# A change to a kernel

A Trainium2 kernel in raw Bass. Each change is traced through the code before it is run; then its result is given, and at the end why.

## The inputs

From the reference program:

~~~python
kernel_name = 'mk_adj_preln_d1_adj_r2_5dbf74'
_drawn_inputs = setup_inputs
def setup_inputs(seed: int=0):
    np.random.seed(seed)
    _w = jnp.asarray
    def _rec_inputs():
        import jax
        import jax.numpy as jnp
        _gk = jax.random.key(seed)
        x = 7.22e-05 + 1 * jax.random.normal(jax.random.fold_in(_gk, 1), (32, 256, 256), jnp.float32)
        _a = jax.random.bernoulli(jax.random.fold_in(_gk, 2), 0.0625, (256, 256))
        _a = jnp.logical_or(_a, jnp.swapaxes(_a, -1, -2))
        _a = jnp.logical_or(_a, jnp.eye(256, dtype=bool))
        _af = _a.astype(jnp.float32)
        _af = _af * jax.random.uniform(jax.random.fold_in(_gk, 3), (256, 256), jnp.float32, 0.05, 0.00390622)
        adj = _af
        return (x, adj)
    x, adj = _rec_inputs()
    def _L0_gnn_setup():
        import jax, jax.numpy as jnp
        import numpy as np
        B, N, D, T = (64, 128, 256, 3)
        def _lin(v, W, b):
            return jnp.einsum('...i,oi->...o', v, W) + b
        key = jax.random.key(seed)
        ks = jax.random.split(key, 12)
        s2 = 1.0 / np.sqrt(2 * D)
        s1 = 1.0 / np.sqrt(D)
        return {'x': jax.random.normal(ks[0], (B, N, D), jnp.float32), 'in_mat': jax.random.uniform(ks[1], (N, N), jnp.float32) / N, 'out_mat': jax.random.uniform(ks[2], (N, N), jnp.float32) / N, 'w3_w': jax.random.normal(ks[3], (D, 2 * D), jnp.float32) * s2, 'w3_b': jnp.zeros((D,), jnp.float32), 'u3_w': jax.random.normal(ks[4], (D, D), jnp.float32) * s1, 'u3_b': jnp.zeros((D,), jnp.float32), 'w4_w': jax.random.normal(ks[5], (D, 2 * D), jnp.float32) * s2, 'w4_b': jnp.zeros((D,), jnp.float32), 'w5_w': jax.random.normal(ks[6], (D, 2 * D), jnp.float32) * s2, 'w5_b': jnp.zeros((D,), jnp.float32), 'u5_w': jax.random.normal(ks[7], (D, D), jnp.float32) * s1, 'u5_b': jnp.zeros((D,), jnp.float32)}
    _L0_gnn_all = _L0_gnn_setup()
    _L0_gnn_in = {k: v for k, v in _L0_gnn_all.items() if k in ('w3_w', 'w3_b', 'u3_w', 'u3_b', 'w4_w', 'w4_b', 'w5_w', 'w5_b', 'u5_w', 'u5_b')}
    del _L0_gnn_all
    return {'x': x, 'adj': adj, 'L0_gnn_w3_w': _L0_gnn_in['w3_w'], 'L0_gnn_w3_b': _L0_gnn_in['w3_b'], 'L0_gnn_u3_w': _L0_gnn_in['u3_w'], 'L0_gnn_u3_b': _L0_gnn_in['u3_b'], 'L0_gnn_w4_w': _L0_gnn_in['w4_w'], 'L0_gnn_w4_b': _L0_gnn_in['w4_b'], 'L0_gnn_w5_w': _L0_gnn_in['w5_w'], 'L0_gnn_w5_b': _L0_gnn_in['w5_b'], 'L0_gnn_u5_w': _L0_gnn_in['u5_w'], 'L0_gnn_u5_b': _L0_gnn_in['u5_b']}
def setup_inputs(seed=0):
    import zlib
    import numpy as np
    out = dict(_drawn_inputs(seed))
    spreads = {'L0_gnn_w3_b': (0.0, 0.417),
     'L0_gnn_u3_b': (0.0, 0.345),
     'L0_gnn_w4_b': (0.0, 0.8),
     'L0_gnn_w5_b': (0.0, 0.1),
     'L0_gnn_u5_b': (0.0, 0.1)}
    factors = {}
    for name, (base, spread) in spreads.items():
        noise = np.random.default_rng([zlib.crc32(name.encode()), seed]).standard_normal(out[name].shape)
        drawn = base * np.exp(spread * noise) if base else spread * noise
        out[name] = jnp.asarray(drawn.astype(out[name].dtype))
    for name, factor in factors.items():
        out[name] = (out[name] * factor).astype(out[name].dtype)
    return out
~~~

## The kernel

This version passes the check below. Parts that the changes do not touch are left out, as marked.

~~~python
from contextlib import ExitStack
import concourse.bass as bass
from concourse import mybir
F32 = mybir.dt.float32
F32R = mybir.dt.float32r
ALU = mybir.AluOpType
ACT = mybir.ActivationFunctionType
P = 128
EPS = 1e-5
STEPS = 3
STREAMS = 2
QD = 4
QP = 32
def gated_graph_network(nc, x, adj, w3_w, w3_b, u3_w, u3_b, w4_w, w4_b, w5_w, w5_b, u5_w, u5_b, out):
    B, N, D = x.shape
    KC = D // P
    NC = N // P
    GB = 2
    COLS = GB * N
    RC = GB * NC
    GROUPS = B // GB
    ROUNDS = GROUPS // STREAMS
    TPR = STEPS * STREAMS
    RUN = RC * KC * QP
    TURN = 16
    SPILL = 16 * QD
    assert KC == 2 and NC == 2 and COLS == 512 and GROUPS % STREAMS == 0 and STREAMS == 2 and RUN == 256
    x_groups = x.rearrange("(g b) (c p) d -> g p b c d", b=GB, p=P)
# ... lines 29 to 31 left out
    with ExitStack() as ctx:
        def sb(name, shape, dt=F32):
            return ctx.enter_context(nc.sbuf_tensor(name, shape, dt))
        def sem(name):
            return ctx.enter_context(nc.semaphore(name))
        def per_stream(name, shape, dt=F32):
            return [sb(f"{name}{s}", shape, dt) for s in range(STREAMS)]
        MATS = ("adj", "u3", "w4", "w3", "w5", "u5")
# ... lines 40 to 45 stand in the diff
        identity = sb("identity", [P, P])
        bias_cols = sb("bias_cols", [P, 5, KC])
        gate_bias = sb("gate_bias", [P, 4, KC])
        table_warm = sb("table_warm", [P, 1])
# ... lines 50 to 55 stand in the diff
        mean_var = per_stream("mean_var", [P, RC, 2])
        var_eps = per_stream("var_eps", [P, RC])
        inv_std = per_stream("inv_std", [P, RC])
        mean_scaled = per_stream("mean_scaled", [P, RC])
        shift = per_stream("shift", [P, RC])
        h0_rows = per_stream("h0_rows", [P, RC, D])
# ... lines 62 to 65 left out
        nat_hi = per_stream("nat_hi", [P, RC, D], F32R)
        nat_lo = per_stream("nat_lo", [P, RC, D], F32R)
        h_t = per_stream("h_t", [P, KC, COLS])
        state_hi = per_stream("state_hi", [P, KC, COLS], F32R)
        state_lo = per_stream("state_lo", [P, KC, COLS], F32R)
        shared = sb("shared", [P, KC, COLS])
        z_gate = sb("z_gate", [P, KC, COLS])
        not_z = sb("not_z", [P, KC, COLS])
        kept_h = sb("kept_h", [P, KC, COLS])
        agg_hi = sb("agg_hi", [P, KC, COLS], F32R)
        agg_lo = sb("agg_lo", [P, KC, COLS], F32R)
        r_gate = sb("r_gate", [P, KC, COLS])
        rh_hi = sb("rh_hi", [P, KC, COLS], F32R)
        rh_lo = sb("rh_lo", [P, KC, COLS], F32R)
        cand = sb("cand", [P, KC, COLS])
        def bank_pair(name):
            return [ctx.enter_context(nc.psum_tensor(f"{name}{c}", [P, 512], F32)) for c in range(2)]
        agg_ps = bank_pair("agg_ps")
        z_ps = bank_pair("z_ps")
        r_ps = bank_pair("r_ps")
        cand_ps = bank_pair("cand_ps")
# ... lines 87 to 92 stand in the diff
        blank_set = sem("blank_set")
        identity_set = sem("identity_set")
        folded_sum = sem("folded_sum")
        mat_turned = sem("mat_turned")
# ... lines 97 to 102 stand in the diff
        ln_scale_done = sem("ln_scale_done")
        h0_done = sem("h0_done")
        h0_turned = sem("h0_turned")
        h0_t_saved = sem("h0_t_saved")
        h0_blocks_done = sem("h0_blocks_done")
        h0_landed = sem("h0_landed")
        out_done = sem("out_done")
        shared_mm = sem("shared_mm")
        agg_mm = sem("agg_mm")
        z_mm = sem("z_mm")
        r_mm = sem("r_mm")
        cand_mm = sem("cand_mm")
        turned_mm = sem("turned_mm")
        shared_saved = sem("shared_saved")
        agg_hi_done = sem("agg_hi_done")
        agg_lo_done = sem("agg_lo_done")
        z_done = sem("z_done")
        r_pre_done = sem("r_pre_done")
        r_done = sem("r_done")
        rh_done = sem("rh_done")
        rh_hi_done = sem("rh_hi_done")
        rh_lo_done = sem("rh_lo_done")
        cand_done = sem("cand_done")
        kept_done = sem("kept_done")
        z_cand_done = sem("z_cand_done")
# ... lines 128 to 132 left out
        state_hi_done = sem("state_hi_done")
        state_lo_done = sem("state_lo_done")
        nat_hi_done = sem("nat_hi_done")
        nat_lo_done = sem("nat_lo_done")
        def count(q, c):
            return 2 * q + (c + 1)
# ... lines 139 to 145 stand in the diff
                    slot(TPR * i + j, j, i, False, True)
            for j in range(STREAMS, TPR):
                slot(TPR * (ROUNDS - 1) + j, j, ROUNDS - 1, False, False)
        LAST = TPR * ROUNDS - 1
# ... lines 150 to 156 stand in the diff
            return h0_t[s][:].rearrange("p m (r k i) -> p k r m i", r=RC, k=KC)[:, c]
        def landed_rows(b):
            return h_rows[:].rearrange("p a (r f) -> p r a f", r=RC)[:, NC * b:NC * (b + 1)]
        def in_order(ap):
            return ap.rearrange("p r (a f) -> p r a f", a=QD)
        block = ctx.enter_context(nc.Block())
        @block.sync
        def _(sp):
            def load_x(g, s):
                sp.dma_start(x_in[s][:].rearrange("p (b c) d -> p b c d", b=GB),
                             x_groups[g]).then_inc(x_loaded[s], 16)
            def load_mat(m):
# ... lines 169 to 182 stand in the diff
                    sp.dma_start(h_scratch[:, :, a].rearrange("m i e -> i m e"),
                                 h_blocks[QP * a:QP * (a + 1)]).then_inc(h_spilled, 16)
                sp.wait_ge(h_spilled, SPILL * (p + 1))
                sp.dma_start(h_rows[:].rearrange("p a e -> p (a e)"),
                             h_scratch.rearrange("m i a e -> (m i) (a e)")).then_inc(h_landed, 16)
            def turn_first(u, s):
                sp.wait_ge(h0_blocks_done, KC * u)
                for m in range(QD):
                    sp.dma_start(h0_scratch[:, :, m].rearrange("a i e -> i a e"),
                                 h0_blocks[QP * m:QP * (m + 1)]).then_inc(h0_spilled, 16)
                sp.wait_ge(h0_spilled, SPILL * u)
                sp.dma_start(h0_t[s][:].rearrange("p m e -> p (m e)"),
# ... lines 195 to 200 stand in the diff
                sp.dma_start(x_out[s][:].rearrange("p (b c) d -> p b c d", b=GB),
                             x_groups[u]).then_inc(residual_loaded[s], 16)
            def store(u, s):
                sp.wait_ge(out_done, 2 * u + 2)
                sp.dma_start(out_groups[u], x_out[s][:].rearrange("p (b c) d -> p b c d", b=GB)
                             ).then_inc(stored[s], 16)
            def slot(q, j, i, first, more):
                back, back_t = place(j - 1)
                last_step = back_t == STEPS - 1
                if j == 2 and more:
                    for s in range(STREAMS):
# ... lines 212 to 225 stand in the diff
                sp.dma_start(out_groups[GROUPS - 1][:, b], x_out[1][:, NC * b:NC * (b + 1)]
                             ).then_inc(stored[1], 16)
            sp.wait_ge(stored[0], 16 * ROUNDS + 16)
            sp.wait_ge(stored[1], 16 * ROUNDS + 32)
        @block.gpsimd
        def _(pool):
            nc.gpsimd.memset(identity[:], 0.0).then_inc(consts_set, 1)
            nc.gpsimd.memset(eps_tile[:], EPS).then_inc(consts_set, 1)
            nc.gpsimd.memset(minus_half[:], -0.5).then_inc(consts_set, 1)
            nc.gpsimd.memset(minus_one[:], -1.0).then_inc(consts_set, 1)
# ... lines 236 to 265 stand in the diff
                ins.then_inc(h0_done, 1)
            def first_rows_hi(u, s):
                act.wait_ge(h0_done, u + 1)
                for b in range(GB):
                    part = slice(NC * b, NC * (b + 1))
                    nc.scalar.activation(nat_hi[s][:, part], h0_rows[s][:, part], ACT.Copy).then_inc(nat_hi_done, 1)
            def first_state_hi(s):
                for c in range(KC):
                    nc.scalar.activation(by_quadrant(state_hi[s][:, c]), first_state(s, c),
                                         ACT.Copy).then_inc(state_hi_done, 1)
            def update_cand(p):
                for c in range(KC):
# ... lines 278 to 318 stand in the diff
                    act.wait_ge(h_landed, TURN * q)
# ... lines 320 to 348 stand in the diff
        def _(dve):
            nc.vector.memset(table_warm[:], 0.0).then_inc(blank_set, 1)
            def layernorm_stats(s, loads):
                dve.wait_ge(x_loaded[s], 16 * loads)
                for rc in range(RC):
                    ins = nc.vector.bn_stats(stats[s][:, rc], x_in[s][:, rc])
                ins.then_inc(stats_done, 1)
            def layernorm_mean_var(s):
                for rc in range(RC):
                    ins = nc.vector.bn_aggr(mean_var[s][:, rc], stats[s][:, rc])
                ins.then_inc(mean_var_done, 1)
            def first_blocks(u, s):
                dve.wait_ge(h0_done, u + 1)
                for k in range(KC):
                    nc.vector.transpose(h0_blocks[:].rearrange("p a (r k i) -> p k r a i", r=RC, k=KC)[:, k],
                                        h0_rows[s][:].rearrange("p r (a j k) -> p k r a j", a=QD, k=KC)[:, k]
                                        ).then_inc(h0_blocks_done, 1)
            def first_rows_lo(q, s):
                for b in range(GB):
                    dve.wait_ge(nat_hi_done, count(q, b))
                    part = slice(NC * b, NC * (b + 1))
                    nc.vector.tensor_tensor(nat_lo[s][:, part], h0_rows[s][:, part],
                                            nat_hi[s][:, part].bitcast(F32), ALU.subtract).then_inc(nat_lo_done, 1)
            def first_state_lo(q, s):
                for c in range(KC):
                    dve.wait_ge(state_hi_done, count(q, c))
                    nc.vector.tensor_tensor(by_quadrant(state_lo[s][:, c]), first_state(s, c),
                                            by_quadrant(state_hi[s][:, c].bitcast(F32)),
                                            ALU.subtract).then_inc(state_lo_done, 1)
            def update(p, s):
                for c in range(KC):
                    dve.wait_ge(cand_done, count(p, c))
                    nc.vector.tensor_tensor(cand[:, c], z_gate[:, c], cand[:, c], ALU.mult).then_inc(z_cand_done, 1)
                    dve.wait_ge(kept_done, count(p, c))
                    dve.wait_ge(z_cand_done, count(p, c))
                    nc.vector.tensor_tensor(h_t[s][:, c], kept_h[:, c], cand[:, c], ALU.add).then_inc(h_done, 1)
            def blocks_of_h(p, s):
                for c in range(KC):
# ... lines 387 to 429 stand in the diff
                    first_rows_lo(q + 1, back)
                if not last_step:
                    for b in range(GB):
                        dve.wait_ge(nat_hi_done, count(q + 1, b))
# ... lines 434 to 443 stand in the diff
                    for b in range(GB):
                        mine = in_order(x_out[back][:, NC * b:NC * (b + 1)])
# ... lines 446 to 486 stand in the diff
            for b in range(GB):
                dve.wait_ge(turned_mm, b + 1)
                mine = x_out[1][:, NC * b:NC * (b + 1)].rearrange("p c (f k) -> p c k f", k=KC)
                nc.vector.tensor_tensor(mine, agg_ps[b][:].rearrange("p (c k f) -> p c k f", c=NC, k=KC), mine,
                                        ALU.add).then_inc(out_done, 1)
        @block.tensor
        def _(pe):
# ... lines 494 to 507 left out
            def waits(signal, q, o):
                return lambda k: pe.wait_ge(signal, count(q, k)) if o == 0 else None
            def wait_whole(signal, q, o):
                return lambda k: pe.wait_ge(signal, whole(q)) if o == 0 and k == 0 else None
            def aggregate(q, s):
                for d in range(KC):
                    cols_d = slice(P * d, P * (d + 1))
                    for b in range(GB):
# ... lines 516 to 522 left out
                        for c in range(NC):
                            rc = NC * b + c
                            mm = pe.matmul(dst, nat_lo[s][:, rc, cols_d], hi["adj"][:, c], start=False,
                                           stop=c == NC - 1)
                    mm.then_inc(agg_mm, 1)
            def close_cand(p):
# ... lines 529 to 567 stand in the diff
                    pe.wait_ge(folded_sum, folded.index(m) + 1)
                else:
                    pe.wait_ge(mat_loaded[m], 16)
                for k in range(2):
                    for o in range(2):
                        if m in on_state:
                            part = rows[m][:, o, 0:D].rearrange("p (f c) -> p c f", c=KC)[:, k]
                        else:
                            part = rows[m][:, o, P * k:P * (k + 1)]
# ... lines 577 to 595 stand in the diff
                pe.wait_ge(h_done, count(LAST, k))
                for b in range(GB):
                    for c in range(NC):
                        at = D * c + P * k
                        mm = pe.transpose(agg_ps[b][:, at:at + P],
                                          h_t[STREAMS - 1][:, k, N * b + P * c:N * b + P * (c + 1)], identity[:])
                    if k == KC - 1:
                        mm.then_inc(turned_mm, 1)
# ... lines 604 to 620 left out
~~~

## The check

Each version is built for the chip and then run in the instruction-level simulator with its race detector on. The run must end, and the outputs must be finite and agree with the reference within bounds. A version can fail by a data race, a semaphore race, a deadlock, NaN or inf, wrong values, a read of memory that it has not written, or a refusal by the build. The simulator fills memory that was never written with NaN and refuses most reads of bytes that still belong to an earlier tile.

## Change 1, to the kernel above

~~~diff
--- before.py
+++ after.py
@@ -40,6 +40,7 @@
         sources = {"adj": adj, "u3": u3_w, "w3": w3_w, "w4": w4_w, "w5": w5_w, "u5": u5_w}
         folded = ("w4", "w3", "w5")
         on_state = ("u3", "u5")
+        WARM_TURNS = 12
         rows = {m: sb(f"rows_{m}", [P, 2, sources[m].shape[1]]) for m in MATS}
         hi = {m: sb(f"{m}_hi", [P, 2, 256], F32R) for m in MATS}
         lo = {m: sb(f"{m}_lo", [P, 2, 256], F32R) for m in MATS}
@@ -50,6 +51,7 @@
         eps_tile = sb("eps_tile", [P, RC])
         minus_half = sb("minus_half", [P, RC])
         minus_one = sb("minus_one", [P, RC])
+        centred = sb("centred", [P, RC, D])
         x_in = per_stream("x_in", [P, RC, D])
         x_out = per_stream("x_out", [P, RC, D])
         stats = per_stream("stats", [P, RC, 6])
@@ -87,6 +89,7 @@
         mat_loaded = {m: sem(f"{m}_loaded") for m in MATS}
         bias_loaded = sem("bias_loaded")
         x_loaded = [sem(f"x_loaded{s}") for s in range(STREAMS)]
+        first_x_loaded = [sem(f"first_x_loaded{b}") for b in range(GB)]
         residual_loaded = [sem(f"residual_loaded{s}") for s in range(STREAMS)]
         stored = [sem(f"stored{s}") for s in range(STREAMS)]
         consts_set = sem("consts_set")
@@ -97,6 +100,12 @@
         mat_hi_set = sem("mat_hi_set")
         mat_lo_set = sem("mat_lo_set")
         bias_set = sem("bias_set")
+        first_stats_done = sem("first_stats_done")
+        first_mean_var_done = sem("first_mean_var_done")
+        first_inv_std_done = sem("first_inv_std_done")
+        first_scale_done = sem("first_scale_done")
+        first_nat_hi_done = sem("first_nat_hi_done")
+        centred_done = sem("centred_done")
         stats_done = sem("stats_done")
         mean_var_done = sem("mean_var_done")
         ln_chain = sem("ln_chain")
@@ -139,7 +148,6 @@
         def whole(q):
             return q + 1
         def run_slots(slot, engine):
-            slot(0, 0, -1, True, True)
             slot(1, 1, 0, False, True)
             with nc.Fori(0, ROUNDS - 1, engines=(engine.engine,), hint_back_edge=True) as i:
                 for j in range(STREAMS, TPR + STREAMS):
@@ -150,7 +158,7 @@
         def place(j):
             return j % STREAMS, (j // STREAMS) % STEPS
         def prep_bank(n):
-            return (*z_ps, *r_ps, *cand_ps)[n]
+            return (*z_ps, *r_ps, *agg_ps)[n]
         def by_quadrant(ap):
             return ap.rearrange("p (r m i) -> p r m i", r=RC, m=QD)
         def first_state(s, c):
@@ -169,14 +177,13 @@
                 sp.dma_start(rows[m][:], sources[m].rearrange("(p c) k -> p c k", c=2)).then_inc(mat_loaded[m], 16)
             for s in range(STREAMS):
                 sp.sem_inc(stored[s], 16)
-            load_x(0, 0)
-            load_mat("u3")
+            for b in range(GB):
+                sp.dma_start(x_in[0][:, NC * b:NC * (b + 1)], x_groups[0][:, b]).then_inc(first_x_loaded[b], 16)
+            load_mat("w4")
+            load_x(1, 1)
             load_mat("w3")
             for n, b in enumerate((w3_b, u3_b, w4_b, w5_b, u5_b)):
                 sp.dma_start(bias_cols[:, n], b.rearrange("(p c) -> p c", c=KC)).then_inc(bias_loaded, 16)
-            load_x(1, 1)
-            load_mat("w5")
-            load_mat("u5")
             def turn_rows(p):
                 sp.wait_ge(h_blocks_done, count(p, KC - 1))
                 for a in range(QD):
@@ -195,6 +202,7 @@
                              h0_scratch.rearrange("a i m e -> (a i) (m e)")).then_inc(h0_landed, 16)
             def refill(u, s):
                 sp.wait_ge(h0_done, u - 1)
+                sp.wait_ge(nat_hi_done, GB)
                 load_x(u, s)
             def load_residual(u, s, i):
                 sp.wait_ge(stored[s], 16 * i + 16)
@@ -212,14 +220,12 @@
                         refill(STREAMS * i + (STREAMS + s), s)
                 if j in (3, 4):
                     load_residual(STREAMS * i + (j - 3), j - 3, i)
-                if not first:
-                    turn_rows(q - 1)
+                turn_rows(q - 1)
                 if j in (4, 5) and more:
                     turn_first(STREAMS * i + (STREAMS + j - 4), j - 4)
-                if first:
-                    turn_first(1, 1)
-                if last_step and not first:
+                if last_step:
                     store(STREAMS * i + back, back)
+            turn_first(1, 1)
             run_slots(slot, sp)
             for b in range(GB):
                 sp.wait_ge(out_done, 2 * (GROUPS - 1) + b + 1)
@@ -236,30 +242,52 @@
             pool.wait_ge(consts_set, 4)
             nc.gpsimd.affine_select(out=identity[:], in_=identity[:], compare_op=ALU.not_equal, fill=1.0,
                                     base=0, pattern=[[-1, P]], channel_multiplier=1).then_inc(identity_set, 1)
-            def ln_scale(u, s):
-                pool.wait_ge(mean_var_done, u + 1)
+            def fold(m):
+                pool.wait_ge(mat_loaded[m], 16)
+                nc.gpsimd.tensor_tensor(rows[m][:, :, 0:D], rows[m][:, :, 0:D], rows[m][:, :, D:2 * D],
+                                        ALU.add).then_inc(folded_sum, 1)
+            def sum_biases():
+                pool.wait_ge(bias_loaded, 80)
+                for gate, (a, b) in enumerate(((0, 1), (2, 1), (3, 4))):
+                    nc.gpsimd.tensor_tensor(gate_bias[:, gate], bias_cols[:, a], bias_cols[:, b],
+                                            ALU.add).then_inc(bias_set, 1)
+                pool.wait_ge(bias_set, 3)
+                nc.gpsimd.tensor_tensor(gate_bias[:, 3], gate_bias[:, 0], minus_one[:, 0:KC],
+                                        ALU.mult).then_inc(bias_set, 1)
+            def ln_scale(n, s):
+                pool.wait_ge(mean_var_done, n + 1)
                 nc.gpsimd.tensor_tensor(var_eps[s][:], mean_var[s][:, :, 1], eps_tile[:], ALU.add).then_inc(ln_chain, 1)
-                pool.wait_ge(ln_chain, 3 * u + 1)
+                pool.wait_ge(ln_chain, 3 * n + 1)
                 nc.gpsimd.tensor_tensor(inv_std[s][:], var_eps[s][:], minus_half[:], ALU.pow).then_inc(ln_chain, 1)
-                pool.wait_ge(ln_chain, 3 * u + 2)
+                pool.wait_ge(ln_chain, 3 * n + 2)
                 nc.gpsimd.tensor_tensor(mean_scaled[s][:], mean_var[s][:, :, 0], inv_std[s][:],
                                         ALU.mult).then_inc(ln_chain, 1)
-                pool.wait_ge(ln_chain, 3 * u + 3)
+                pool.wait_ge(ln_chain, 3 * n + 3)
                 nc.gpsimd.tensor_tensor(shift[s][:], mean_scaled[s][:], minus_one[:],
                                         ALU.mult).then_inc(ln_scale_done, 1)
-            for s in range(STREAMS):
-                ln_scale(s, s)
-            with pool.Fori(1, ROUNDS) as i:
+            def first_inv_std(n, s, part):
+                pool.wait_ge(first_mean_var_done, n)
+                span = slice(part[0], part[-1] + 1)
+                nc.gpsimd.tensor_scalar(inv_std[s][:, span], mean_var[s][:, span, 1], EPS, -0.5, ALU.add,
+                                        ALU.pow).then_inc(first_inv_std_done, 1)
+            for b in range(GB):
+                first_inv_std(b + 1, 0, range(NC * b, NC * (b + 1)))
+            for m in folded:
+                fold(m)
+            first_inv_std(GB + 1, 1, range(RC))
+            sum_biases()
+            with pool.Fori(0, ROUNDS - 1) as i:
                 for s in range(STREAMS):
                     ln_scale(STREAMS * i + s, s)
         @block.scalar
         def _(act):
             act.dma_start(rows["adj"][:], adj.rearrange("(c p) k -> p c k", p=P)).then_inc(mat_loaded["adj"], 16)
-            act.dma_start(rows["w4"][:], w4_w.rearrange("(p c) k -> p c k", c=2)).then_inc(mat_loaded["w4"], 16)
+            act.dma_start(rows["u3"][:], u3_w.rearrange("(p c) k -> p c k", c=2)).then_inc(mat_loaded["u3"], 16)
             act.wait_ge(blank_set, 1)
             nc.scalar.activation(table_warm[:], table_warm[:], ACT.Sigmoid)
-            def normalise(u, s):
-                act.wait_ge(ln_scale_done, u + 1)
+            act.dma_start(rows["w5"][:], w5_w.rearrange("(p c) k -> p c k", c=2)).then_inc(mat_loaded["w5"], 16)
+            act.dma_start(rows["u5"][:], u5_w.rearrange("(p c) k -> p c k", c=2)).then_inc(mat_loaded["u5"], 16)
+            def normalise(s):
                 for rc in range(RC):
                     ins = nc.scalar.activation(h0_rows[s][:, rc], x_in[s][:, rc], ACT.Relu,
                                                bias=shift[s][:, rc:rc + 1], scale=inv_std[s][:, rc:rc + 1])
@@ -278,41 +306,43 @@
                     act.wait_ge(cand_mm, count(p, c))
                     nc.scalar.activation(cand[:, c], cand_ps[c][:], ACT.Tanh,
                                          bias=gate_bias[:, 2, c:c + 1]).then_inc(cand_done, 1)
+            def save_agg_hi(q):
+                for c in range(KC):
+                    act.wait_ge(agg_mm, count(q, c))
+                    nc.scalar.activation(agg_hi[:, c], agg_ps[c][:], ACT.Copy).then_inc(agg_hi_done, 1)
+            def save_shared(q):
+                for c in range(KC):
+                    act.wait_ge(shared_mm, count(q, c))
+                    nc.scalar.activation(shared[:, c], z_ps[c][:], ACT.Copy).then_inc(shared_saved, 1)
+            def reset(q):
+                for c in range(KC):
+                    act.wait_ge(r_pre_done, count(q, c))
+                    nc.scalar.activation(r_gate[:, c], r_gate[:, c], ACT.Sigmoid,
+                                         bias=gate_bias[:, 1, c:c + 1]).then_inc(r_done, 1)
+                for c in range(KC):
+                    act.wait_ge(rh_done, count(q, c))
+                    nc.scalar.activation(rh_hi[:, c], r_gate[:, c], ACT.Copy).then_inc(rh_hi_done, 1)
+            def z_sigmoids(q, c):
+                act.wait_ge(z_mm, count(q, c))
+                nc.scalar.activation(z_gate[:, c], z_ps[c][:], ACT.Sigmoid, bias=gate_bias[:, 0, c:c + 1])
+                nc.scalar.activation(not_z[:, c], z_ps[c][:], ACT.Sigmoid, scale=-1.0,
+                                     bias=gate_bias[:, 3, c:c + 1]).then_inc(z_done, 1)
             def slot(q, j, i, first, more):
                 s, t = place(j)
                 back, back_t = place(j - 1)
                 last_step = back_t == STEPS - 1
                 u_next = STREAMS * i + (STREAMS + back)
-                if not first:
-                    update_cand(q - 1)
-                for c in range(KC):
-                    act.wait_ge(agg_mm, count(q, c))
-                    nc.scalar.activation(agg_hi[:, c], agg_ps[c][:], ACT.Copy).then_inc(agg_hi_done, 1)
-                if first:
-                    normalise(1, 1)
+                update_cand(q - 1)
+                save_agg_hi(q)
                 if not last_step:
                     for c in range(KC):
                         act.wait_ge(h_done, count(q - 1, c))
                         nc.scalar.activation(state_hi[back][:, c], h_t[back][:, c], ACT.Copy).then_inc(state_hi_done, 1)
-                for c in range(KC):
-                    act.wait_ge(shared_mm, count(q, c))
-                    nc.scalar.activation(shared[:, c], z_ps[c][:], ACT.Copy).then_inc(shared_saved, 1)
-                for c in range(KC):
-                    act.wait_ge(r_pre_done, count(q, c))
-                    nc.scalar.activation(r_gate[:, c], r_gate[:, c], ACT.Sigmoid,
-                                         bias=gate_bias[:, 1, c:c + 1]).then_inc(r_done, 1)
-                for c in range(KC):
-                    act.wait_ge(rh_done, count(q, c))
-                    nc.scalar.activation(rh_hi[:, c], r_gate[:, c], ACT.Copy).then_inc(rh_hi_done, 1)
-                def z_sigmoids(c):
-                    act.wait_ge(z_mm, count(q, c))
-                    nc.scalar.activation(z_gate[:, c], z_ps[c][:], ACT.Sigmoid, bias=gate_bias[:, 0, c:c + 1])
-                    nc.scalar.activation(not_z[:, c], z_ps[c][:], ACT.Sigmoid, scale=-1.0,
-                                         bias=gate_bias[:, 3, c:c + 1]).then_inc(z_done, 1)
-                if not first:
-                    act.wait_ge(kept_done, count(q - 1, KC - 1))
-                    act.wait_ge(z_cand_done, count(q - 1, KC - 1))
-                z_sigmoids(0)
+                save_shared(q)
+                reset(q)
+                act.wait_ge(kept_done, count(q - 1, KC - 1))
+                act.wait_ge(z_cand_done, count(q - 1, KC - 1))
+                z_sigmoids(q, 0)
                 if last_step and more:
                     first_rows_hi(u_next, back)
                 if not last_step:
@@ -320,29 +350,49 @@
                     for b in range(GB):
                         nc.scalar.activation(in_order(nat_hi[back][:, NC * b:NC * (b + 1)]), landed_rows(b),
                                              ACT.Copy).then_inc(nat_hi_done, 1)
-                z_sigmoids(1)
+                z_sigmoids(q, 1)
                 if last_step and more:
                     act.wait_ge(h0_landed, TURN * u_next)
                     first_state_hi(back)
                 if more and j in (STEPS, STEPS + 1):
-                    normalise(STREAMS * i + (STREAMS + j - STEPS), j - STEPS)
+                    act.wait_ge(ln_scale_done, STREAMS * i + (1 + j - STEPS))
+                    normalise(j - STEPS)
             def mat_hi(n):
                 act.wait_ge(mat_turned, n + 1)
                 nc.scalar.activation(hi[MATS[n]][:].rearrange("p k o -> p (k o)"), prep_bank(n)[:],
                                      ACT.Copy).then_inc(mat_hi_set, 1)
+            def first_nat_hi(b):
+                act.wait_ge(first_scale_done, b + 1)
+                for c in range(NC):
+                    rc = NC * b + c
+                    nc.scalar.activation(nat_hi[0][:, rc], x_in[0][:, rc], ACT.Relu, bias=shift[0][:, rc:rc + 1],
+                                         scale=inv_std[0][:, rc:rc + 1]
+                                         ).then_inc(nat_hi_done if c == NC - 1 else first_nat_hi_done, 1)
             mat_hi(0)
+            first_nat_hi(0)
             mat_hi(1)
-            normalise(0, 0)
-            first_rows_hi(0, 0)
+            first_nat_hi(1)
             mat_hi(2)
             for c in range(KC):
                 act.wait_ge(h0_turned, c + 1)
-                nc.scalar.activation(first_state(0, c), by_quadrant(agg_ps[c][:]), ACT.Copy).then_inc(h0_t_saved, 1)
-            act.wait_ge(h0_t_saved, 2)
-            first_state_hi(0)
-            for n in range(3, len(MATS)):
-                mat_hi(n)
+                nc.scalar.activation(state_hi[0][:, c], cand_ps[c][:], ACT.Relu).then_inc(state_hi_done, 1)
+            save_agg_hi(0)
+            mat_hi(3)
+            save_shared(0)
+            mat_hi(4)
+            for c in range(KC):
+                act.wait_ge(state_lo_done, c + 1)
+                nc.scalar.activation(first_state(0, c), by_quadrant(cand_ps[c][:]), ACT.Relu).then_inc(h0_t_saved, 1)
+            mat_hi(5)
+            act.wait_ge(first_scale_done, GB + 1)
+            normalise(1)
             act.wait_ge(bias_set, 4)
+            reset(0)
+            z_sigmoids(0, 0)
+            first_rows_hi(1, 1)
+            z_sigmoids(0, 1)
+            act.wait_ge(h0_landed, TURN)
+            first_state_hi(1)
             run_slots(slot, act)
             update_cand(LAST)
         @block.vector
@@ -387,43 +437,53 @@
                     dve.wait_ge(h_done, count(p, c))
                     nc.vector.transpose(h_blocks[:].rearrange("p m (r j k) -> p k r m j", r=RC, k=KC)[:, c],
                                         by_quadrant(h_t[s][:, c])).then_inc(h_blocks_done, 1)
+            def save_agg_lo(q):
+                for c in range(KC):
+                    dve.wait_ge(agg_hi_done, count(q, c))
+                    nc.vector.tensor_tensor(agg_lo[:, c], agg_ps[c][:], agg_hi[:, c].bitcast(F32),
+                                            ALU.subtract).then_inc(agg_lo_done, 1)
+            def r_sums(q):
+                for c in range(KC):
+                    dve.wait_ge(r_mm, count(q, c))
+                    dve.wait_ge(shared_saved, count(q, c))
+                    nc.vector.tensor_tensor(r_gate[:, c], r_ps[c][:], shared[:, c], ALU.add).then_inc(r_pre_done, 1)
+            def reset_state(q, old):
+                for c in range(KC):
+                    dve.wait_ge(r_done, count(q, c))
+                    nc.vector.tensor_tensor(by_quadrant(r_gate[:, c]), by_quadrant(r_gate[:, c]), old(c),
+                                            ALU.mult).then_inc(rh_done, 1)
+            def save_rh_lo(q):
+                dve.wait_ge(rh_hi_done, count(q, KC - 1))
+                nc.vector.tensor_tensor(rh_lo[:], r_gate[:], rh_hi[:].bitcast(F32), ALU.subtract).then_inc(rh_lo_done, 1)
+            def keep_state(q, old):
+                for c in range(KC):
+                    dve.wait_ge(z_done, count(q, c))
+                    nc.vector.tensor_tensor(by_quadrant(kept_h[:, c]), by_quadrant(not_z[:, c]), old(c),
+                                            ALU.mult).then_inc(kept_done, 1)
             def slot(q, j, i, first, more):
                 s, t = place(j)
                 back, back_t = place(j - 1)
                 last_step = back_t == STEPS - 1
-                if not first:
-                    update(q - 1, back)
-                    blocks_of_h(q - 1, back)
-                for c in range(KC):
-                    dve.wait_ge(agg_hi_done, count(q, c))
-                    nc.vector.tensor_tensor(agg_lo[:, c], agg_ps[c][:], agg_hi[:, c].bitcast(F32),
-                                            ALU.subtract).then_inc(agg_lo_done, 1)
+                update(q - 1, back)
+                blocks_of_h(q - 1, back)
+                save_agg_lo(q)
                 if not last_step:
                     for c in range(KC):
                         dve.wait_ge(state_hi_done, count(q + 1, c))
                         nc.vector.tensor_tensor(state_lo[back][:, c], h_t[back][:, c],
                                                 state_hi[back][:, c].bitcast(F32),
                                                 ALU.subtract).then_inc(state_lo_done, 1)
-                if first:
-                    first_blocks(1, 1)
                 if j in (4, 5) and more:
                     dve.wait_ge(h0_landed, TURN * (STREAMS * i + (STREAMS + j - 5)))
                     first_blocks(STREAMS * i + (STREAMS + j - 4), j - 4)
                 def old(c):
                     return first_state(s, c) if t == 0 else by_quadrant(h_t[s][:, c])
-                for c in range(KC):
-                    dve.wait_ge(r_mm, count(q, c))
-                    dve.wait_ge(shared_saved, count(q, c))
-                    nc.vector.tensor_tensor(r_gate[:, c], r_ps[c][:], shared[:, c], ALU.add).then_inc(r_pre_done, 1)
-                for c in range(KC):
-                    dve.wait_ge(r_done, count(q, c))
-                    nc.vector.tensor_tensor(by_quadrant(r_gate[:, c]), by_quadrant(r_gate[:, c]), old(c),
-                                            ALU.mult).then_inc(rh_done, 1)
+                r_sums(q)
+                reset_state(q, old)
                 if j in (2, 3) and more:
-                    layernorm_stats(j - 2, i + 2)
-                    dve.wait_ge(stats_done, STREAMS * i + j + 1)
-                dve.wait_ge(rh_hi_done, count(q, KC - 1))
-                nc.vector.tensor_tensor(rh_lo[:], r_gate[:], rh_hi[:].bitcast(F32), ALU.subtract).then_inc(rh_lo_done, 1)
+                    layernorm_stats(j - 2, i + (2 if j == 3 else 1))
+                    dve.wait_ge(stats_done, STREAMS * i + (j - 1))
+                save_rh_lo(q)
                 if j in (2, 3) and more:
                     layernorm_mean_var(j - 2)
                 if last_step and more:
@@ -434,10 +494,7 @@
                         nc.vector.tensor_tensor(in_order(nat_lo[back][:, NC * b:NC * (b + 1)]), landed_rows(b),
                                                 in_order(nat_hi[back][:, NC * b:NC * (b + 1)].bitcast(F32)),
                                                 ALU.subtract).then_inc(nat_lo_done, 1)
-                for c in range(KC):
-                    dve.wait_ge(z_done, count(q, c))
-                    nc.vector.tensor_tensor(by_quadrant(kept_h[:, c]), by_quadrant(not_z[:, c]), old(c),
-                                            ALU.mult).then_inc(kept_done, 1)
+                keep_state(q, old)
                 if last_step and not first:
                     dve.wait_ge(residual_loaded[back], 16 * i + 16)
                     dve.wait_ge(h_landed, TURN * q)
@@ -446,41 +503,73 @@
                         nc.vector.tensor_tensor(mine, landed_rows(b), mine, ALU.add).then_inc(out_done, 1)
                 if last_step and more:
                     first_state_lo(q + 1, back)
-            def fold(m):
-                dve.wait_ge(mat_loaded[m], 16)
-                nc.vector.tensor_tensor(rows[m][:, :, 0:D], rows[m][:, :, 0:D], rows[m][:, :, D:2 * D],
-                                        ALU.add).then_inc(folded_sum, 1)
             def mat_lo(n):
                 m = MATS[n]
                 dve.wait_ge(mat_hi_set, n + 1)
                 nc.vector.tensor_tensor(lo[m][:].rearrange("p k o -> p (k o)"), prep_bank(n)[:],
                                         hi[m][:].rearrange("p k o -> p (k o)").bitcast(F32),
                                         ALU.subtract).then_inc(mat_lo_set, 1)
-            def sum_biases():
-                dve.wait_ge(bias_loaded, 80)
-                for gate, (a, b) in enumerate(((0, 1), (2, 1), (3, 4))):
-                    nc.vector.tensor_tensor(gate_bias[:, gate], bias_cols[:, a], bias_cols[:, b],
-                                            ALU.add).then_inc(bias_set, 1)
-                dve.wait_ge(bias_set, 3)
-                nc.vector.tensor_scalar(gate_bias[:, 3], gate_bias[:, 0], -1.0, None, ALU.mult).then_inc(bias_set, 1)
-            layernorm_stats(0, 1)
-            dve.wait_ge(stats_done, 1)
-            layernorm_mean_var(0)
-            fold("w4")
+            def first_mean_var(n, s, part):
+                for rc in part:
+                    ins = nc.vector.bn_stats(stats[s][:, rc], x_in[s][:, rc])
+                ins.then_inc(first_stats_done, 1)
+                dve.wait_ge(first_stats_done, n)
+                for rc in part:
+                    ins = nc.vector.bn_aggr(mean_var[s][:, rc], stats[s][:, rc])
+                ins.then_inc(first_mean_var_done, 1)
+            def first_shift(n, s, part):
+                dve.wait_ge(first_inv_std_done, n)
+                span = slice(part[0], part[-1] + 1)
+                nc.vector.scalar_tensor_tensor(shift[s][:, span], mean_var[s][:, span, 0], -1.0, inv_std[s][:, span],
+                                               ALU.mult, ALU.mult).then_inc(first_scale_done, 1)
+            def centre(b):
+                for c in range(NC):
+                    rc = NC * b + c
+                    ins = nc.vector.tensor_scalar(centred[:, rc], x_in[0][:, rc], inv_std[0][:, rc:rc + 1],
+                                                  shift[0][:, rc:rc + 1], ALU.mult, ALU.add)
+                ins.then_inc(centred_done, 1)
+            def first_nat_lo(b):
+                dve.wait_ge(centred_done, b + 1)
+                dve.wait_ge(nat_hi_done, b + 1)
+                part = slice(NC * b, NC * (b + 1))
+                nc.vector.scalar_tensor_tensor(nat_lo[0][:, part], centred[:, part], 0.0,
+                                               nat_hi[0][:, part].bitcast(F32), ALU.max,
+                                               ALU.subtract).then_inc(nat_lo_done, 1)
+            halves = [range(NC * b, NC * (b + 1)) for b in range(GB)]
+            for b in range(GB):
+                dve.wait_ge(first_x_loaded[b], 16)
+                first_mean_var(b + 1, 0, halves[b])
+            first_shift(1, 0, halves[0])
             mat_lo(0)
+            dve.wait_ge(first_scale_done, 1)
+            centre(0)
+            first_shift(2, 0, halves[1])
+            first_nat_lo(0)
+            dve.wait_ge(first_scale_done, 2)
+            centre(1)
             mat_lo(1)
-            fold("w3")
-            first_rows_lo(0, 0)
+            first_nat_lo(1)
             mat_lo(2)
-            fold("w5")
-            first_state_lo(0, 0)
+            for c in range(KC):
+                dve.wait_ge(state_hi_done, c + 1)
+                nc.vector.scalar_tensor_tensor(state_lo[0][:, c], cand_ps[c][:], 0.0, state_hi[0][:, c].bitcast(F32),
+                                               ALU.max, ALU.subtract).then_inc(state_lo_done, 1)
+            save_agg_lo(0)
             mat_lo(3)
-            sum_biases()
+            dve.wait_ge(x_loaded[1], 16)
+            first_mean_var(3, 1, range(RC))
             mat_lo(4)
+            first_shift(3, 1, range(RC))
+            r_sums(0)
             mat_lo(5)
-            layernorm_stats(1, 1)
-            dve.wait_ge(stats_done, 2)
-            layernorm_mean_var(1)
+            first_blocks(1, 1)
+            for c in range(KC):
+                dve.wait_ge(h0_t_saved, c + 1)
+            reset_state(0, lambda c: first_state(0, c))
+            save_rh_lo(0)
+            first_rows_lo(1, 1)
+            keep_state(0, lambda c: first_state(0, c))
+            first_state_lo(1, 1)
             run_slots(slot, dve)
             update(LAST, STREAMS - 1)
             dve.wait_ge(residual_loaded[1], 16 * ROUNDS)
@@ -529,39 +618,35 @@
                 for o in range(KC):
                     product(cand_ps[o], "u5", o, rh_hi, rh_lo, waits(rh_hi_done, p, o), wait_whole(rh_lo_done, p, o),
                             False, cand_mm)
+            def state_product(q, s):
+                for o in range(KC):
+                    product(z_ps[o], "u3", o, state_hi[s], state_lo[s], waits(state_hi_done, q, o),
+                            waits(state_lo_done, q, o), True, shared_mm)
+            def reset_product(q, o):
+                product(r_ps[o], "w4", o, agg_hi, agg_lo, waits(agg_hi_done, q, o), waits(agg_lo_done, q, o),
+                        True, r_mm)
+            def update_product(q, o):
+                pe.wait_ge(shared_saved, count(q, o))
+                product(z_ps[o], "w3", o, agg_hi, agg_lo, waits(agg_hi_done, q, o), waits(agg_lo_done, q, o),
+                        False, z_mm)
+            def open_cand(q, o):
+                product(cand_ps[o], "w5", o, agg_hi, agg_lo, waits(agg_hi_done, q, o),
+                        waits(agg_lo_done, q, o), True, None)
             def slot(q, j, i, first, more):
                 s, t = place(j)
-                if first:
-                    pe.wait_ge(mat_lo_set, 1)
-                    pe.wait_ge(h0_t_saved, 2)
-                else:
-                    close_cand(q - 1)
+                close_cand(q - 1)
                 aggregate(q, s)
-                if first:
-                    pe.wait_ge(mat_lo_set, 2)
                 for o in range(KC):
-                    if not first:
-                        pe.wait_ge(z_done, count(q - 1, o))
-                    product(z_ps[o], "u3", o, state_hi[s], state_lo[s], waits(state_hi_done, q, o),
-                            waits(state_lo_done, q, o), True, shared_mm)
-                if first:
-                    pe.wait_ge(mat_lo_set, 4)
+                    pe.wait_ge(z_done, count(q - 1, o))
+                state_product(q, s)
                 for o in range(KC):
-                    if not first:
-                        pe.wait_ge(r_pre_done, count(q - 1, o))
-                    product(r_ps[o], "w4", o, agg_hi, agg_lo, waits(agg_hi_done, q, o), waits(agg_lo_done, q, o),
-                            True, r_mm)
+                    pe.wait_ge(r_pre_done, count(q - 1, o))
+                    reset_product(q, o)
                 for o in range(KC):
-                    pe.wait_ge(shared_saved, count(q, o))
-                    product(z_ps[o], "w3", o, agg_hi, agg_lo, waits(agg_hi_done, q, o), waits(agg_lo_done, q, o),
-                            False, z_mm)
-                if first:
-                    pe.wait_ge(mat_lo_set, 6)
+                    update_product(q, o)
                 for o in range(KC):
-                    if not first:
-                        pe.wait_ge(cand_done, count(q - 1, o))
-                    product(cand_ps[o], "w5", o, agg_hi, agg_lo, waits(agg_hi_done, q, o),
-                            waits(agg_lo_done, q, o), True, None)
+                    pe.wait_ge(cand_done, count(q - 1, o))
+                    open_cand(q, o)
             def turn_mat(n):
                 m = MATS[n]
                 if m in folded:
@@ -577,19 +662,68 @@
                         at = 256 * k + P * o
                         mm = pe.transpose(prep_bank(n)[:, at:at + P], part, identity[:])
                 mm.then_inc(mat_turned, 1)
+            def first_aggregate_hi(b):
+                cols_b = slice(N * b, N * (b + 1))
+                for c in range(NC):
+                    rc = NC * b + c
+                    if c == 0:
+                        pe.wait_ge(first_nat_hi_done, b + 1)
+                    else:
+                        pe.wait_ge(nat_hi_done, b + 1)
+                    for d in range(KC):
+                        pe.matmul(agg_ps[d][:, cols_b], nat_hi[0][:, rc, P * d:P * (d + 1)], hi["adj"][:, c],
+                                  start=rc == 0, stop=False, skip_group_check=True)
+                    if rc == 0:
+                        pe.wait_ge(mat_lo_set, 1)
+                    for d in range(KC):
+                        pe.matmul(agg_ps[d][:, cols_b], nat_hi[0][:, rc, P * d:P * (d + 1)], lo["adj"][:, c],
+                                  start=False, stop=False, skip_group_check=True)
+            def first_aggregate_lo(b):
+                pe.wait_ge(nat_lo_done, b + 1)
+                for d in range(KC):
+                    for c in range(NC):
+                        mm = pe.matmul(agg_ps[d][:, N * b:N * (b + 1)], nat_lo[0][:, NC * b + c, P * d:P * (d + 1)],
+                                       hi["adj"][:, c], start=False, stop=c == NC - 1, skip_group_check=True)
+                    if b == GB - 1:
+                        mm.then_inc(agg_mm, 1)
+            def turn_first_rows(b):
+                pe.wait_ge(centred_done, b + 1)
+                for k in range(KC):
+                    for rc in range(NC * b, NC * (b + 1)):
+                        part = centred[:, rc].rearrange("p (f c) -> p c f", c=KC)[:, k]
+                        mm = pe.transpose(cand_ps[k][:, P * rc:P * (rc + 1)], part, identity[:])
+                    if b == GB - 1:
+                        mm.then_inc(h0_turned, 1)
             pe.wait_ge(identity_set, 1)
+            for n in range(WARM_TURNS):
+                pe.transpose(agg_ps[1][:, 0:P], identity[:], identity[:])
             turn_mat(0)
             turn_mat(1)
+            pe.wait_ge(mat_hi_set, 1)
+            first_aggregate_hi(0)
             turn_mat(2)
-            pe.wait_ge(h0_done, 1)
-            for k in range(KC):
-                for rc in range(RC):
-                    part = h0_rows[0][:, rc].rearrange("p (f c) -> p c f", c=KC)[:, k]
-                    mm = pe.transpose(agg_ps[k][:, P * rc:P * (rc + 1)], part, identity[:])
-                mm.then_inc(h0_turned, 1)
+            turn_first_rows(0)
+            first_aggregate_hi(1)
+            first_aggregate_lo(0)
+            turn_first_rows(1)
+            first_aggregate_lo(1)
             turn_mat(3)
+            pe.wait_ge(mat_lo_set, 2)
+            state_product(0, 0)
+            pe.wait_ge(agg_lo_done, 1)
             turn_mat(4)
+            pe.wait_ge(mat_lo_set, 3)
+            reset_product(0, 0)
+            pe.wait_ge(mat_lo_set, 4)
+            reset_product(0, 1)
             turn_mat(5)
+            for o in range(KC):
+                update_product(0, o)
+            pe.wait_ge(mat_lo_set, 5)
+            pe.wait_ge(h0_t_saved, KC)
+            for o in range(KC):
+                open_cand(0, o)
+            pe.wait_ge(mat_lo_set, 6)
             run_slots(slot, pe)
             close_cand(LAST)
             for k in range(KC):
~~~

### Trace

1. The diff, hunk by hunk.
 - Constants, `centred`, new semaphores: `WARM_TURNS = 12`, one SBUF buffer of 4 KiB per partition, `first_x_loaded`, `first_stats_done`, `first_mean_var_done`, `first_inv_std_done`, `first_scale_done`, `first_nat_hi_done`, `centred_done`.
 - `run_slots`: `slot(0, 0, -1, True, True)` goes. `prep_bank` becomes z0, z1, r0, r1, agg0, agg1.
 - Sync: x group 0 loads in halves; u3, w5 and u5 leave this queue and w4 joins it; `refill` gains `nat_hi_done >= GB`; `turn_first(1, 1)` moves ahead of the slots.
 - Pool: folds, bias sums and `first_inv_std` arrive; `ln_scale` counts from n = 0 in the loop.
 - Scalar: u3, w5 and u5 loads; `normalise(s)` loses its wait and its u; slot 0 is written out by hand; `normalise(0, 0)` goes.
 - Vector: slot 0 is written out, with `centre`, `first_nat_lo` and `first_blocks(1, 1)`.
 - Tensor: slot 0 is written out, with split aggregates, turns into `cand_ps` and warm transposes into agg1.

2. Names and space. Does any call still use an old signature? `normalise(1)` and `normalise(j - STEPS)` match `def normalise(s)`. `z_sigmoids(q, c)` is called as `z_sigmoids(0, 0)` and `z_sigmoids(q, 1)`. `centred` adds 4 KiB. The printed large buffers are 18 KiB of rows, 24 KiB of hi/lo matrices, and 4 KiB for each activation buffer, about 150 KiB altogether, far below the roughly 208 KiB of the Trainium skill's SBUF page. Nothing fails here.

3. Operands on new engines. Pool's `fold`, `sum_biases` and `first_inv_std` touch only SBUF (`rows`, `gate_bias`, `mean_var`, `inv_std`), so the rule that GpSimd has no PSUM path is kept. The Vector `scalar_tensor_tensor` on state_lo reads one PSUM tensor, `cand_ps[c]`, and one SBUF tensor, `state_hi`, which keeps to one PSUM input.

4. First aggregate and accumulation bits. Does `start=rc == 0` lose the second half? For d = 0 and 1 the rc = 0 matmul clears its whole bank. The b = 1 matmuls address columns 256..511, whose bits are then clear, so the first overwrites and the rest add. Warm transposes in agg1 precede this in the PE queue and are cleared. No later `start=True` lands in agg before `turn_mat(4)`. `turn_first_rows` uses the cand banks. The sums stand.

5. Reuse of prep banks. z0 and z1 are needed by `state_product(0, 0)` after `pe.wait_ge(mat_lo_set, 2)`, so both readers of matrices 0 and 1 are done. agg0 is turned into by w5 after `agg_lo_done >= 1`, and `save_agg_lo` c = 0 itself followed `agg_hi_done`. r0 and r1 are used after `mat_lo_set` 3 and 4. agg1 is turned into by u5 after `reset_product(0, 0)`, whose `waits(agg_lo_done, 0, 0)` reaches count 2 at k = 1. cand is rewritten after `h0_t_saved >= 2`; Scalar's reads there wait on `state_lo_done`, so the Vector reads of cand are ordered too. These close.

6. Early chain. Pool's `first_inv_std(1)` needs `first_mean_var_done >= 1`, then 2; Vector supplies both before its `first_shift(1)`. The folds depend only on loads. `first_inv_std(3)` needs mean_var 3, which Vector reaches after `mat_lo(3)`; that needs the w3 turn, which follows fold 2 on Pool and precedes Pool's third inverse. No cycle. Vector's `first_shift(3)` then raises `first_scale_done` to 3, and Scalar's `normalise(1)` may run.

7. Counting `h0_done`. Who increments it now? The only line printed is `ins.then_inc(h0_done, 1)` at the end of `normalise`, outside its rc loop, so one per call. Before the change `normalise(0, 0)` made it 1 and `normalise(1, 1)` made it 2. Now stream 0 goes through `first_nat_hi`, which increments `nat_hi_done` or `first_nat_hi_done`, and through `state_hi_done` and `h0_t_saved`; none of these is `h0_done`. After `normalise(1)` the value is 1.

8. Waits on `h0_done`. Do they take the lower base? `first_blocks(u, s)` is unchanged: `dve.wait_ge(h0_done, u + 1)`. Vector's prologue calls `first_blocks(1, 1)`, so it waits for 2. `first_rows_hi` is also unchanged: `act.wait_ge(h0_done, u + 1)`, and Scalar's `first_rows_hi(1, 1)` waits for 2. The next `normalise` calls are in Scalar's slot with `j in (STEPS, STEPS + 1)`, inside `run_slots(slot, act)`, after that very call.

9. Following Vector. It passes `r_sums(0)` and `mat_lo(5)`, then stops at `first_blocks(1, 1)` with `h0_done` = 1. `reset_state(0, ...)` stands behind it, so `rh_done` remains 0. Scalar has run `normalise(1)`, passes `bias_set >= 4`, and in `reset(0)` finishes the r sigmoids, then stops at `act.wait_ge(rh_done, 1)`. Tensor runs through `open_cand` and `mat_lo_set` 6, then stops in slot 1's `close_cand(0)` at `rh_hi_done`. Sync stops in `turn_first(1, 1)` at `h0_blocks_done >= 2`. Pool finishes its prologue and waits in `ln_scale(0, 0)` on `mean_var_done`, which only Vector's slots raise. No engine left can raise `h0_done`.

10. Could an unseen line supply the missing increment? Hunk offsets between Scalar's printed lines agree (266 to 294, 278 to 306), so nothing is changed in that gap. The omitted Tensor lines and the closing lines are untouched by the change. In the passing version the two `normalise` calls already account exactly for the 2 that `first_blocks(1, 1)` required, leaving no need for another source.

11. Were that one wait passable, would the rest hold? `refill(3, 1)` waits `h0_done >= 2`, which now means group 2 normalised, in Scalar's slot j = 3. Sync waits at j = 2 before `turn_rows(q - 1)`, while Scalar's j = 2 slot needs `h_landed` from those rows. That is a second cycle from the same shifted count.

12. Earlier faults? Refilling `x_in[0]` against `centre`'s reads: Scalar's `normalise(1)` comes after its wait on `h0_turned`, which PE raises after `centred_done >= 2`, so the `h0_done` wait carries that order. No race was found before the stall in steps 4 to 6.

13. Weighing. The stall at `first_blocks(1, 1)` holds on every schedule: the wait wants 2 and only one increment precedes it. The second cycle in `refill` is met later. The forecast is that the run hangs in the prologue, before the first loop trip and before any output is stored.

Verdict before the run: it deadlocks (chance of passing: 4 in 100).

### Result

The version was refused by the build.

~~~text
AssertionError: tensor_scalar on nc.gpsimd: op0=add and op1=pow must each be one of bypass, add, subtract, mult, max, min, is_equal, is_gt, is_ge, is_le, is_lt, the Pool engine's TENSOR_SCALAR op set (neuron-cc: NCC_IXCG966 "Instruction engine check failed (Pool)"; a bit-vector op pair is a Vector-engine-only form there, NCC_IBIR766). not_equal and the bit-vector ops run on nc.vector.tensor_scalar; divide, pow, mod and abs_max on neither engine's tensor_scalar
  line 752, in kernel: gated_graph_network(nc, *args, out)
  line 236, in gated_graph_network: @block.gpsimd
  line 274, in _: first_inv_std(b + 1, 0, range(NC * b, NC * (b + 1)))
  line 271, in first_inv_std: nc.gpsimd.tensor_scalar(inv_std[s][:, span], mean_var[s][:, span, 1], EPS, -0.5, ALU.add,
~~~

## Trying a fix

The build refuses `nc.gpsimd.tensor_scalar` in `first_inv_std` (line 271, called at line 274): `op1=pow` is outside Pool's listed set. The change added that fused line; `ln_scale` takes the same power by `tensor_tensor`, which passed. Moving it to Vector would not help, since `pow` is on neither engine's `tensor_scalar`. The repair tried here takes add and power as two Pool `tensor_tensor` instructions, with a completion wait between them on a separate semaphore, because `ln_chain` and `first_inv_std_done` are counted elsewhere.

Behind it stands the fault of steps 7 to 11: group 0 no longer raises `h0_done`, so group u brings it to u. `first_blocks` and `first_rows_hi` must wait for u. `refill` must ask 2i + 1 on both streams, which is `u - 1 - s`.

~~~diff
--- before.py
+++ after.py
@@ -103,4 +103,5 @@
         first_stats_done = sem("first_stats_done")
         first_mean_var_done = sem("first_mean_var_done")
+        first_var_eps_done = sem("first_var_eps_done")
         first_inv_std_done = sem("first_inv_std_done")
         first_scale_done = sem("first_scale_done")
@@ -202,5 +203,5 @@
                              h0_scratch.rearrange("a i m e -> (a i) (m e)")).then_inc(h0_landed, 16)
             def refill(u, s):
-                sp.wait_ge(h0_done, u - 1)
+                sp.wait_ge(h0_done, u - 1 - s)
                 sp.wait_ge(nat_hi_done, GB)
                 load_x(u, s)
@@ -269,5 +270,8 @@
                 pool.wait_ge(first_mean_var_done, n)
                 span = slice(part[0], part[-1] + 1)
-                nc.gpsimd.tensor_scalar(inv_std[s][:, span], mean_var[s][:, span, 1], EPS, -0.5, ALU.add,
+                nc.gpsimd.tensor_tensor(var_eps[s][:, span], mean_var[s][:, span, 1], eps_tile[:, span],
+                                        ALU.add).then_inc(first_var_eps_done, 1)
+                pool.wait_ge(first_var_eps_done, n)
+                nc.gpsimd.tensor_tensor(inv_std[s][:, span], var_eps[s][:, span], minus_half[:, span],
                                         ALU.pow).then_inc(first_inv_std_done, 1)
             for b in range(GB):
@@ -294,5 +298,5 @@
                 ins.then_inc(h0_done, 1)
             def first_rows_hi(u, s):
-                act.wait_ge(h0_done, u + 1)
+                act.wait_ge(h0_done, u)
                 for b in range(GB):
                     part = slice(NC * b, NC * (b + 1))
@@ -409,5 +413,5 @@
                 ins.then_inc(mean_var_done, 1)
             def first_blocks(u, s):
-                dve.wait_ge(h0_done, u + 1)
+                dve.wait_ge(h0_done, u)
                 for k in range(KC):
                     nc.vector.transpose(h0_blocks[:].rearrange("p a (r k i) -> p k r a i", r=RC, k=KC)[:, k],
~~~

Both Pool operations have the form that `ln_scale` already uses, and the new semaphore counts 1, 2, 3 with n. `normalise(1)` now releases `first_blocks(1, 1)`, and each refill asks for a count already reached before its slot. Vector's reads of `x_in[0]` precede the refill through `h0_blocks_done` in `turn_first(1, 1)`. The risk left is a race or a further refusal in the rewritten prologue that the build stop hid; passing is likelier than not. Chance of passing: 77 in 100.

The patched version passed the check.

The pass confirms that the split power builds and that the `h0_done` counts agree; the patched version was not run on a chip. It cures the refusal and gives up only the fused instruction. No run tested the three wait edits alone. The twice-used "must" is too strong: one `h0_done` increment for group 0 would also mend the counts, and stream 0's `refill` could ask for 2i.

## Why change 1 failed

The deciding rule comes from the message: an ALU op that Pool takes in one instruction may be refused in another, and `pow` is refused in the scalar form. Before the change the power built because `ln_scale` took it with the exponents in `minus_half`, a tensor. The build stopped while tracing Pool's prologue, so no semaphore or value came into play.

On a chip. The build refuses this version, so no program exists and nothing reaches a chip.

The trace in hindsight. Step 3 went wrong. It asked whether Pool's operands lie in SBUF, named `first_inv_std`, and stopped at "so the rule that GpSimd has no PSUM path is kept"; the ops `ALU.add, ALU.pow` were assumed legal for `tensor_scalar`. The printed code held a warning: `ln_scale` spends a separate add and a `tensor_tensor` with a memset tensor `minus_half` on this same power, where a fused scalar form would have been shorter. The exact op set comes only from the message.

Step 6 then treated `first_inv_std` as running, and step 13's "holds on every schedule" has no meaning without a program. Its forecast of a hang was false, since the build stopped first.

Steps 7 to 9 and 11 found a second fault that no run reached, since the build stopped first. Their counts agree with the code. The patched version lowers the waits of `first_blocks` and `first_rows_hi` to u and that of `refill` to `u - 1 - s`, which is one lower on stream 1 and unchanged on stream 0; this removes both stalls.

To carry over. When a change moves arithmetic to Pool or fuses two steps into a `tensor_scalar`, check each ALU op against that instruction's op set as well as the operands' memory. A `pow` that the old code wrote as `tensor_tensor` with a constant tensor is a reason to doubt the fused form.
